# A change to a kernel

A Trainium2 kernel in raw Bass. Each change is traced through the code before it is run; then its result is given, and at the end why.

## The inputs

From the reference program:

~~~python
kernel_name = 'mk_adj_preln_d2_adj_256_de66d6'
_drawn_inputs = setup_inputs
def setup_inputs(seed: int = 0):
    np.random.seed(seed)
    _w = jnp.asarray
    def _rec_inputs():
        import jax
        import jax.numpy as jnp
        _gk = jax.random.key(seed)
        x = -0.0005146 + 1 * jax.random.normal(jax.random.fold_in(_gk, 1), (8, 2048, 256), jnp.float32)
        _w = (1.0 + jnp.arange(2048, dtype=jnp.float32)) ** -0.5
        _w = _w / _w.mean()
        _pij = jnp.clip(0.015625 * _w[:, None] * _w[None, :], 0.0, 1.0)
        _a = jax.random.uniform(jax.random.fold_in(_gk, 2), (8, 2048, 2048)) < _pij
        adj = _a.astype(jnp.int32)
        return x, adj
    x, adj = _rec_inputs()
    def _L0_gnn_setup():
        import jax, jax.numpy as jnp
        import numpy as np
        B, N, C, OUT, S = (4, 2048, 256, 256, 25)
        DENSITY = 0.008
        key = jax.random.key(seed)
        kA, kX, kW = jax.random.split(key, 3)
        A = jax.random.bernoulli(kA, DENSITY, (B, N, N)).astype(jnp.int32)
        X = jax.random.normal(kX, (B, N, C), dtype=jnp.float32)
        W = jax.random.normal(kW, (2 * C, OUT), dtype=jnp.float32) * np.float32(1.0 / np.sqrt(2 * C))
        b = jnp.zeros((OUT,), dtype=jnp.float32)
        return {'A': A, 'X': X, 'W': W, 'b': b}
    _L0_gnn_all = _L0_gnn_setup()
    _L0_gnn_in = {k: v for k, v in _L0_gnn_all.items() if k in ('W', 'b', )}
    del _L0_gnn_all
    def _L1_gnn_setup():
        import jax, jax.numpy as jnp
        import numpy as np
        NEG_BIG = -9000000000000000.0
        ALPHA = 0.2
        key = jax.random.key(seed)
        k1, k2, k3, k4 = jax.random.split(key, 4)
        B, N, Fin, Fout = (8, 2048, 256, 256)
        h = jax.random.normal(k1, (B, N, Fin), dtype=jnp.float32)
        adj = jax.random.randint(k2, (B, N, N), 0, 2, dtype=jnp.int32)
        limW = 1.414 * np.sqrt(6.0 / (Fin + Fout))
        W = jax.random.uniform(k3, (Fin, Fout), jnp.float32, -limW, limW)
        lima = 1.414 * np.sqrt(6.0 / (2 * Fout + 1))
        a = jax.random.uniform(k4, (2 * Fout, 1), jnp.float32, -lima, lima)
        return {'h': h, 'adj': adj, 'W': W, 'a': a}
    _L1_gnn_all = _L1_gnn_setup()
    _L1_gnn_in = {k: v for k, v in _L1_gnn_all.items() if k in ('W', 'a', )}
    del _L1_gnn_all
    return {
        "x": x,
        "adj": adj,
        "L0_gnn_W": _L0_gnn_in["W"],
        "L0_gnn_b": _L0_gnn_in["b"],
        "L1_gnn_W": _L1_gnn_in["W"],
        "L1_gnn_a": _L1_gnn_in["a"],
    }
def setup_inputs(seed=0):
    import zlib
    import numpy as np
    out = dict(_drawn_inputs(seed))
    spreads = {'L0_gnn_b': (0.0, 0.1)}
    factors = {}
    for name, (base, spread) in spreads.items():
        noise = np.random.default_rng([zlib.crc32(name.encode()), seed]).standard_normal(out[name].shape)
        drawn = base * np.exp(spread * noise) if base else spread * noise
        out[name] = jnp.asarray(drawn.astype(out[name].dtype))
    for name, factor in factors.items():
        out[name] = (out[name] * factor).astype(out[name].dtype)
    return out
~~~

## The kernel

This version passes the check below.

~~~python
from contextlib import ExitStack
import concourse.bass as bass
from concourse import mybir
P = 128
GRAPHS, NODES, CH = 8, 2048, 256
PICKS = 25
TILES_PER_GRAPH = NODES // P
TILES = GRAPHS * TILES_PER_GRAPH
TABLE_ROWS = NODES + 1
TABLE_GRAPHS = 3
ZERO_RUN = (TABLE_GRAPHS - 1) * TABLE_ROWS * CH // P
ROUNDS = (PICKS + 7) // 8
GROUP = 8
GROUPS = NODES // GROUP
TOP = 8 * ROUNDS
NORM_LEAD, UPDATE_LAG, MASK_LAG, ATTEND_LAG, MULTIPLY_LAG, RESULT_LAG = 18, 2, 17, 18, 19, 20
LN_EPS = 1e-5
NEWTON_STEPS = 3
ROOT_PARTS = 2 + 3 * NEWTON_STEPS
NORM_PARTS = ROOT_PARTS + 3
KEY_PARTS = 5 + 2 * ROUNDS
ROOT_GUESS = 0x5F3759DF
LEAKY_SLOPE = 0.2
NEG_BIG = -9e15
CHUNKS = NODES // 512
PHASES = [
    (0, 2, "np", "np"),
    (2, 4, "npu", "npu"),
    (4, 16, "npu", "npu"),
    (16, 18, "npu", "npuo"),
    (18, 20, "npuoca", "npuocam"),
    (20, 22, "npuocamr", "npuocamr"),
    (22, 110, "npuocamr", "npuocamr"),
    (110, 128, "puocamr", "puocamr"),
    (128, 130, "uocamr", "uocamr"),
    (130, 132, "ocamr", "oamr"),
    (132, 144, "oamr", "oamr"),
    (144, 146, "oamr", "amr"),
    (146, 148, "mr", "r"),
]
def run_steps(eng, body):
    for first, end, even, odd in PHASES:
        if end - first == 2:
            body(first, 0, even)
            body(first + 1, 1, odd)
            continue
        with eng.Fori(0, (end - first) // 2) as pair:
            body(pair * 2 + first, 0, even)
            body(pair * 2 + (first + 1), 1, odd)
def wait(eng, sem, count):
    if not isinstance(count, int) or count > 0:
        eng.wait_ge(sem, count)
def hold(eng, sem, count):
    eng.wait_ge(sem, count)
    eng.nop(nofuse=True)
def in_slot(tile, slot):
    return (tile - slot) // 2 + 1
def graph_layers(nc, x, adj, w0, b0, w1, a1, out):
    fp32, bf16 = mybir.dt.float32, mybir.dt.bfloat16
    i32, u32 = mybir.dt.int32, mybir.dt.uint32
    ALU = mybir.AluOpType
    ACT = mybir.ActivationFunctionType
    AX = mybir.AxisListType
    x_rows = x.rearrange("g n c -> (g n) c")
    adj_rows = adj.rearrange("g n m -> (g n) m")
    out_rows = out.rearrange("g n c -> (g n) c")
    table = nc.dram_tensor("table", [TABLE_GRAPHS * TABLE_ROWS, CH], fp32, kind="Internal").ap()
    x1_rows = nc.dram_tensor("x1_rows", [GRAPHS * NODES, CH], fp32, kind="Internal").ap()
    def tile_rows(rows, tile):
        return rows[bass.ds(tile * P, P), :]
    def table_tile(tile):
        graph_slot = tile // TILES_PER_GRAPH % TABLE_GRAPHS
        return table[bass.ds(graph_slot * TABLE_ROWS + tile % TILES_PER_GRAPH * P, P), :]
    with ExitStack() as ctx:
        def sb(name, shape, dt=fp32):
            return ctx.enter_context(nc.sbuf_tensor(name, shape, dt))
        def ps(name, shape, dt=fp32):
            return ctx.enter_context(nc.psum_tensor(name, shape, dt))
        def sem(name):
            return ctx.enter_context(nc.semaphore(name))
        def sem2(name):
            return [sem(f"{name}{i}") for i in range(2)]
        ident = sb("ident", [P, P])
        ident_b = sb("ident_b", [P, P], bf16)
        ones = sb("ones", [P, P])
        byte_w = sb("byte_w", [P, P // GROUP], bf16)
        group_base = sb("group_base", [P, GROUPS])
        group_bits = sb("group_bits", [P, TOP, GROUP], i32)
        group_off = sb("group_off", [P, TOP, GROUP], i32)
        table_base = sb("table_base", [P, 9])
        w0_sb = sb("w0_sb", [P, 4, CH])
        b0_sb = sb("b0_sb", [1, CH])
        w1s = sb("w1s", [P, 2, CH + 1])
        wa = sb("wa", [P, 4])
        w2_bc = sb("w2_bc", [P, 2, P])
        ln_stats = sb("ln_stats", [P, NORM_LEAD, 6])
        ln_mv = sb("ln_mv", [P, NORM_LEAD, 2])
        ln_var = sb("ln_var", [P, NORM_LEAD])
        ln_root = sb("ln_root", [P, NORM_LEAD])
        ln_err = sb("ln_err", [P, NORM_LEAD])
        ln_scale = sb("ln_scale", [P, 2, 2])
        ln_shift = sb("ln_shift", [P, 2, 2])
        first_scale = sb("first_scale", [P, NORM_LEAD])
        first_shift = sb("first_shift", [P, NORM_LEAD])
        x_norm = sb("x_norm", [P, 2, CH])
        h_out = sb("h_out", [P, 2, CH])
        adj_pick = sb("adj_pick", [P, NODES], i32)
        is_nbr = sb("is_nbr", [P, NODES], bf16)
        is_nbr_t = sb("is_nbr_t", [P, TILES_PER_GRAPH, P], bf16)
        group_val = sb("group_val", [P, 2, GROUPS])
        top_val = sb("top_val", [P, TOP])
        top_int = sb("top_int", [P, TOP], i32)
        top_col = sb("top_col", [P, TOP], i32)
        nbr_bits = sb("nbr_bits", [P, TOP, GROUP], i32)
        col_keys = sb("col_keys", [P, TOP, GROUP])
        keys = sb("keys", [P, 2, TOP * GROUP])
        top_keys = sb("top_keys", [P, TOP])
        picks = sb("picks", [P, 2, PICKS], u32)
        rows = sb("rows", [P, 2, PICKS * CH])
        x_upd = sb("x_upd", [P, 2, CH])
        h_upd = sb("h_upd", [P, 2, CH])
        agg = sb("agg", [P, CH])
        ha_t = sb("ha_t", [P, 4, P])
        x1 = sb("x1", [P, 2, CH])
        h2 = sb("h2", [P, CH])
        h2_t = sb("h2_t", [P, 2, P])
        wh = sb("wh", [P, 2 * TILES_PER_GRAPH, CH + 1])
        s1 = sb("s1", [P, 2 * TILES_PER_GRAPH])
        s2 = sb("s2", [P, 2 * NODES])
        adj_att = sb("adj_att", [P, NODES], i32)
        off_mask = sb("off_mask", [P, NODES], bf16)
        s2_cur = sb("s2_cur", [P, NODES])
        row_max = sb("row_max", [P, 1])
        e = sb("e", [P, 2, NODES])
        neg_pre = sb("neg_pre", [P, 1])
        neg_max = sb("neg_max", [P, 2])
        prob_t = sb("prob_t", [P, CHUNKS, 4, P])
        inv_sum = sb("inv_sum", [P, 1])
        x1_att = sb("x1_att", [P, 2, CH])
        result = sb("result", [P, 2, CH])
        zeros = wh[:].rearrange("p t c -> p (t c)")[:, 0:ZERO_RUN]
        first_x = rows[:, 0, 0:NORM_LEAD * CH].rearrange("p (t c) -> p t c", c=CH)
        first_h = rows[:, 1, 0:NORM_LEAD * CH].rearrange("p (t c) -> p t c", c=CH)
        a_bc, a_prod = e[:, 0, 0:2 * CH], e[:, 0, 2 * CH:3 * CH]
        ident_zero = e[:, 1, 0:P]
        group_base_i = adj_att[:, 0:GROUPS]
        table_base_i = adj_att[:, GROUPS:GROUPS + 9]
        update_ps = ps("update_ps", [P, 512])
        y_ps, wh_ps, s2_ps = update_ps[:, 0:CH], update_ps[:, 0:CH + 1], update_ps[:, CH + 128:CH + 256]
        nbr_ps = [ps(f"nbr_ps{i}", [P, 8, P], bf16) for i in range(2)]
        byte_ps = ps("byte_ps", [P, 512])
        pt_ps = [ps(f"pt_ps{i}", [P, 4, P]) for i in range(2)]
        att_ps = ps("att_ps", [P, 512])
        weights_loaded, x_first_loaded = sem("weights_loaded"), [sem(f"x_first_loaded{i}") for i in range(3)]
        pool_made, dve_consts_made, wa_made = sem("pool_made"), sem("dve_consts_made"), sem("wa_made")
        ident_made, first_shift_made = sem("ident_made"), sem("first_shift_made")
        zeros_made, zero_stored = sem("zeros_made"), sem("zero_stored")
        x_norm_loaded, adj_pick_loaded, x_upd_loaded = sem2("x_norm_loaded"), sem("adj_pick_loaded"), sem2("x_upd_loaded")
        h_upd_loaded, adj_att_loaded, x1_att_loaded = sem2("h_upd_loaded"), sem("adj_att_loaded"), sem2("x1_att_loaded")
        rows_loaded = sem2("rows_loaded")
        h_stored, x1_stored, result_stored = sem2("h_stored"), sem2("x1_stored"), sem2("result_stored")
        dve_done = sem("dve_done")
        ln_shift_made, h_made = sem("ln_shift_made"), sem("h_made")
        nbr_made, nbr_ps_made, nbr_t_made, byte_made = sem("nbr_made"), sem("nbr_ps_made"), sem("nbr_t_made"), sem("byte_made")
        vals_made, picks_made = sem("vals_made"), sem("picks_made")
        agg_made, ha_ps_made, ha_t_made, y_made = sem("agg_made"), sem("ha_ps_made"), sem("ha_t_made"), sem("y_made")
        x1_made, h2_made, h2_ps_made, h2_t_made = sem("x1_made"), sem("h2_made"), sem("h2_ps_made"), sem("h2_t_made")
        wh_ps_made, s2_made = sem("wh_ps_made"), sem("s2_made")
        s2_cur_made, mask_made, masked_made = sem("s2_cur_made"), sem("mask_made"), sem("masked_made")
        pre_made, neg_max_made, prob_made = sem("pre_made"), sem("neg_max_made"), sem("prob_made")
        pt_ps_made, pt_made, att_made = sem("pt_ps_made"), sem("pt_made"), sem("att_made")
        result_made = sem("result_made")
        block = ctx.enter_context(nc.Block())
        @block.sync
        def _(sp):
            third = NORM_LEAD // 3
            for i, loaded in enumerate(x_first_loaded):
                sp.dma_start(first_x[:, i * third:(i + 1) * third, :],
                             x_rows[i * third * P:(i + 1) * third * P, :].rearrange("(t p) c -> p t c", p=P)
                             ).then_inc(loaded, 16)
            sp.dma_start(adj_pick[:], tile_rows(adj_rows, 0)).then_inc(adj_pick_loaded, 16)
            sp.dma_start(w1s[:, :, 0:CH], w1.rearrange("(k p) o -> p k o", p=P)).then_inc(weights_loaded, 16)
            sp.dma_start(a_bc, a1.rearrange("n a -> a n").broadcast_to([P, 2 * CH])).then_inc(weights_loaded, 16)
            sp.dma_start(w0_sb[:], w0.rearrange("(k p) o -> p k o", p=P)).then_inc(weights_loaded, 16)
            sp.dma_start(b0_sb[:], b0.rearrange("(a n) -> a n", a=1)).then_inc(weights_loaded, 16)
            def store_first():
                sp.wait_ge(zeros_made, 1)
                sp.dma_start(table[NODES:TABLE_ROWS, :], zeros[0:1, 0:CH]).then_inc(zero_stored, 16)
                others = table[TABLE_ROWS:TABLE_GRAPHS * TABLE_ROWS, :].rearrange("r c -> (r c)")
                sp.dma_start(others.rearrange("(p f) -> p f", p=P), zeros).then_inc(zero_stored, 16)
                for tile in range(NORM_LEAD):
                    if tile == TILES_PER_GRAPH:
                        sp.wait_ge(zero_stored, 32)
                        for stored in h_stored:
                            sp.wait_ge(stored, TILES_PER_GRAPH // 2 * 16)
                    sp.wait_ge(h_made, tile + 1)
                    sp.dma_start(table_tile(tile), first_h[:, tile, :]).then_inc(h_stored[tile % 2], 16)
            def step(k, slot, stages):
                nrm, upd, mask, mul = k + NORM_LEAD, k - UPDATE_LAG, k - MASK_LAG, k - MULTIPLY_LAG
                if "p" in stages and not (isinstance(k, int) and k == 0):
                    sp.wait_ge(nbr_made, k)
                    sp.dma_start(adj_pick[:], tile_rows(adj_rows, k)).then_inc(adj_pick_loaded, 16)
                if "o" in stages:
                    wait(sp, mask_made, mask)
                    sp.dma_start(adj_att[:], tile_rows(adj_rows, mask)).then_inc(adj_att_loaded, 16)
                if "u" in stages:
                    wait(sp, x1_made, upd - 1)
                    sp.dma_start(x_upd[:, slot, :], tile_rows(x_rows, upd)).then_inc(x_upd_loaded[slot], 16)
                    wait(sp, ha_ps_made, upd - 1)
                    wait(sp, h_stored[slot], in_slot(upd, slot) * 16)
                    sp.dma_start(h_upd[:, slot, :], table_tile(upd)).then_inc(h_upd_loaded[slot], 16)
                if "n" in stages:
                    wait(sp, h_made, nrm - 1)
                    sp.dma_start(x_norm[:, slot, :], tile_rows(x_rows, nrm)).then_inc(x_norm_loaded[slot], 16)
                if "m" in stages:
                    wait(sp, result_made, mul - 1)
                    wait(sp, x1_stored[1 - slot], in_slot(mul, 1 - slot) * 16)
                    sp.dma_start(x1_att[:, 1 - slot, :], tile_rows(x1_rows, mul)).then_inc(x1_att_loaded[1 - slot], 16)
                if isinstance(k, int) and k == 0:
                    store_first()
            run_steps(sp, step)
            for stored in (*h_stored, *x1_stored, *result_stored):
                sp.wait_ge(stored, TILES // 2 * 16)
            sp.wait_ge(zero_stored, 32)
        @block.gpsimd
        def _(pool):
            pool.memset(ident_zero, 0.0).then_inc(pool_made, 1)
            pool.memset(ones[:], 1.0).then_inc(pool_made, 1)
            pool.memset(byte_w[:], 0.0).then_inc(pool_made, 1)
            pool.iota(group_base_i, [[-GROUPS, GROUPS]], base=GROUPS * GROUPS, channel_multiplier=0).then_inc(pool_made, 1)
            pool.iota(table_base_i, [[0, 3], [TABLE_ROWS, TABLE_GRAPHS]], base=NODES,
                      channel_multiplier=0).then_inc(pool_made, 1)
            pool.iota(group_off[:], [[0, TOP], [1, GROUP]], base=0, channel_multiplier=0).then_inc(pool_made, 1)
            for o in range(GROUP):
                pool.memset(group_bits[:, :, o:o + 1], 1 << (GROUP - 1 - o)).then_inc(pool_made, 1)
            pool.wait_ge(pool_made, 14)
            pool.affine_select(out=ident[:], in_=ident_zero, compare_op=ALU.not_equal, fill=1.0, base=0,
                               pattern=[[-1, P]], channel_multiplier=1).then_inc(pool_made, 1)
            for o in range(GROUP):
                pool.affine_select(out=byte_w[:], in_=byte_w[:], compare_op=ALU.not_equal,
                                   fill=float(1 << (GROUP - 1 - o)), base=-o,
                                   pattern=[[-GROUP, P // GROUP]], channel_multiplier=1).then_inc(pool_made, 1)
                pool.wait_ge(pool_made, 16 + o)
            pool.memset(zeros, 0.0).then_inc(zeros_made, 1)
            pool.wait_ge(zero_stored, 32)
            def step(k, slot, stages):
                if "p" in stages:
                    graph = k // TILES_PER_GRAPH
                    for stored in h_stored:
                        pool.wait_ge(stored, (graph + 1) * (TILES_PER_GRAPH // 2 * 16))
                    if isinstance(k, int) and k == 0:
                        pool.wait_ge(h_made, NORM_LEAD)
                    if isinstance(k, int) and k == 1:
                        for stored in h_stored:
                            pool.wait_ge(stored, NORM_LEAD // 2 * 16)
                    wait(pool, agg_made, k - 1)
                    hold(pool, picks_made, k + 1)
                    for i in range(PICKS):
                        pool.indirect_dma_start(
                            out=rows[:, slot, i * CH:(i + 1) * CH], out_offset=None, in_=table,
                            in_offset=bass.IndirectOffsetOnAxis(ap=picks[:, slot, i:i + 1], axis=0),
                        ).then_inc(rows_loaded[slot], 16)
            run_steps(pool, step)
        @block.vector
        def _(dve):
            dones = [0]
            def done(instruction):
                instruction.then_inc(dve_done, 1)
                dones[0] += 1
                return dones[0]
            def after(count):
                dve.wait_ge(dve_done, count)
            def restart():
                after(dones[0])
                dve.sem_clear(dve_done)
                dones[0] = 0
            def norm_root(part, scale, columns):
                var, root, err = ln_var[:, columns], ln_root[:, columns], ln_err[:, columns]
                if part == 0:
                    return dve.tensor_scalar(var, ln_mv[:, columns, 1], LN_EPS, None, ALU.add)
                if part == 1:
                    return dve.tensor_scalar(root.bitcast(i32), var.bitcast(i32), -0.5, float(ROOT_GUESS),
                                             ALU.mult, ALU.add)
                if part % 3 == 2:
                    return dve.tensor_tensor(err, root, root, ALU.mult)
                if part % 3 == 0:
                    return dve.scalar_tensor_tensor(err, err, -0.5, var, ALU.mult, ALU.mult)
                return dve.scalar_tensor_tensor(scale if part == ROOT_PARTS - 1 else root, err, 1.5, root,
                                                ALU.add, ALU.mult)
            for tile in range(NORM_LEAD):
                if tile % (NORM_LEAD // 3) == 0:
                    dve.wait_ge(x_first_loaded[tile // (NORM_LEAD // 3)], 16)
                last = dve.bn_stats(ln_stats[:, tile, :], first_x[:, tile, :])
            done(last)
            dve.wait_ge(pool_made, 23)
            dve.tensor_copy(group_base[:], group_base_i).then_inc(dve_consts_made, 1)
            dve.tensor_copy(table_base[:], table_base_i).then_inc(dve_consts_made, 1)
            dve.tensor_copy(ident_b[:], ident[:]).then_inc(dve_consts_made, 1)
            dve.wait_ge(dve_consts_made, 3)
            restart()
            def first_norm():
                for tile in range(NORM_LEAD):
                    last = dve.bn_aggr(ln_mv[:, tile, :], ln_stats[:, tile, :])
                after(done(last))
                for part in range(ROOT_PARTS):
                    after(done(norm_root(part, first_scale[:], slice(0, NORM_LEAD))))
                dve.scalar_tensor_tensor(first_shift[:], ln_mv[:, :, 0], -1.0, first_scale[:], ALU.mult,
                                         ALU.mult).then_inc(first_shift_made, 1)
            def weight_constants():
                dve.wait_ge(weights_loaded, 64)
                for half in range(2):
                    for k in range(2):
                        n = 2 * half + k
                        after(done(dve.tensor_tensor(a_prod, w1s[:, k, 0:CH], a_bc[:, half * CH:(half + 1) * CH], ALU.mult)))
                        after(done(dve.tensor_reduce(out=wa[:, n:n + 1], in_=a_prod, axis=AX.X, op=ALU.add)))
                for k in range(2):
                    dve.tensor_copy(w1s[:, k, CH:CH + 1], wa[:, k:k + 1]).then_inc(dve_consts_made, 1)
                    dve.tensor_scalar(w2_bc[:, k, :], ones[:], wa[:, 2 + k:3 + k], None,
                                      ALU.mult).then_inc(dve_consts_made, 1)
                dve.wait_ge(zero_stored, 32)
                dve.memset(wh[:, :, CH:CH + 1], 1.0).then_inc(dve_consts_made, 1)
                dve.wait_ge(dve_consts_made, 8)
            def step(k, slot, stages):
                nrm, upd, mask = k + NORM_LEAD, k - UPDATE_LAG, k - MASK_LAG
                att, res = k - ATTEND_LAG, k - RESULT_LAG
                if "p" in stages:
                    wait(dve, nbr_ps_made, k * 2)
                    dve.wait_ge(adj_pick_loaded, (k + 1) * 16)
                    dve.tensor_scalar(is_nbr[:], adj_pick[:], 0, None, ALU.not_equal).then_inc(nbr_made, 1)
                if isinstance(k, int) and k == 0:
                    first_norm()
                def maximum(part):
                    quarter = slice(part * CH // 4, (part + 1) * CH // 4)
                    return dve.tensor_reduce(
                        out=agg[:, quarter], in_=rows[:, slot, :].rearrange("p (k c) -> p c k", c=CH)[:, quarter, :],
                        axis=AX.X, op=ALU.max)
                def group_round(part):
                    n = part // 2
                    eight, now, then = top_val[:, 8 * n:8 * n + 8], group_val[:, n % 2, :], group_val[:, 1 - n % 2, :]
                    if part % 2 == 0:
                        return done(dve.max(eight, now))
                    return done(dve.match_replace(then, eight, now, 0.0))
                def make_mask():
                    dve.wait_ge(adj_att_loaded, (mask + 1) * 16)
                    wait(dve, masked_made, mask)
                    dve.tensor_scalar(off_mask[:], adj_att[:], 0, NEG_BIG, ALU.is_le,
                                      ALU.mult).then_inc(mask_made, 1)
                if "u" in stages:
                    dve.wait_ge(rows_loaded[slot], in_slot(upd, slot) * (PICKS * 16))
                    wait(dve, ha_ps_made, upd)
                    for part in range(3):
                        maximum(part)
                    maximum(3).then_inc(agg_made, 1)
                if "p" in stages:
                    dve.wait_ge(byte_made, k + 1)
                    based = done(dve.scalar_tensor_tensor(group_val[:, 1, :], byte_ps[:, 0:GROUPS], 0.0, group_base[:],
                                                          ALU.is_gt, ALU.mult))
                if "p" in stages:
                    after(based)
                    dve.tensor_tensor(group_val[:, 0, :], group_val[:, 1, :], byte_ps[:, 0:GROUPS],
                                      ALU.add).then_inc(vals_made, 1)
                if "a" in stages:
                    dve.wait_ge(mask_made, att + 1)
                    wait(dve, pt_ps_made, (att - 1) * CHUNKS)
                    if "c" in stages:
                        dve.wait_ge(s2_cur_made, att + 1)
                    dve.nop(nofuse=True)
                    dve.tensor_tensor_reduce(out=e[:, slot, :], in0=s2_cur[:], in1=off_mask[:], scale=1.0,
                                             scalar=-3.0e38, op0=ALU.add, op1=ALU.max,
                                             accum_out=row_max[:]).then_inc(masked_made, 1)
                if "p" in stages:
                    hold(dve, vals_made, k + 1)
                    grouped = group_round(0)
                if "o" in stages:
                    make_mask()
                if "p" in stages:
                    after(grouped)
                    grouped = group_round(1)
                if "a" in stages:
                    dve.wait_ge(masked_made, att + 1)
                    pre = done(dve.tensor_scalar(neg_pre[:], row_max[:], s1[:, bass.ds(att % (2 * TILES_PER_GRAPH), 1)],
                                                 -1.0, ALU.add, ALU.mult))
                if "r" in stages:
                    dve.wait_ge(att_made, res + 1)
                    inv = done(dve.reciprocal(inv_sum[:], att_ps[:, CH:CH + 1]))
                if "p" in stages:
                    after(grouped)
                    grouped = group_round(2)
                if "n" in stages:
                    dve.wait_ge(x_norm_loaded[slot], in_slot(nrm - NORM_LEAD, slot) * 16)
                    wait(dve, h_made, nrm - 1)
                    stats = done(dve.bn_stats(ln_stats[:, 0, :], x_norm[:, slot, :]))
                if "p" in stages:
                    after(grouped)
                    grouped = group_round(3)
                if "r" in stages:
                    dve.wait_ge(x1_att_loaded[slot], in_slot(res, slot) * 16)
                    wait(dve, result_stored[slot], (in_slot(res, slot) - 1) * 16)
                    after(inv)
                    dve.scalar_tensor_tensor(result[:, slot, :], att_ps[:, 0:CH], inv_sum[:], x1_att[:, slot, :],
                                             ALU.mult, ALU.add).then_inc(result_made, 1)
                if "p" in stages:
                    for part in range(4, 2 * ROUNDS - 1):
                        after(grouped)
                        grouped = group_round(part)
                if "u" in stages:
                    dve.wait_ge(y_made, upd + 1)
                    dve.wait_ge(x_upd_loaded[slot], in_slot(upd, slot) * 16)
                    wait(dve, x1_stored[slot], (in_slot(upd, slot) - 1) * 16)
                    dve.scalar_tensor_tensor(x1[:, slot, :], y_ps, 0.0, x_upd[:, slot, :], ALU.max,
                                             ALU.add).then_inc(x1_made, 1)
                    wait(dve, h2_made, upd - 1)
                def leaky():
                    dve.wait_ge(pre_made, att + 1)
                    dve.scalar_tensor_tensor(e[:, slot, :], e[:, slot, :], LEAKY_SLOPE, e[:, slot, :], ALU.mult, ALU.max)
                    wait(dve, prob_made, att - 1)
                    after(pre)
                    dve.scalar_tensor_tensor(neg_max[:, slot:slot + 1], neg_pre[:], LEAKY_SLOPE, neg_pre[:], ALU.mult,
                                             ALU.min).then_inc(neg_max_made, 1)
                c = slice(0 if "n" in stages else 1, 2 if "u" in stages else 1)
                last_norm = last_key = 0
                def norm_part(part):
                    if part == 0:
                        if "u" not in stages:
                            return stats
                        dve.wait_ge(x1_made, upd + 1)
                        return done(dve.bn_stats(ln_stats[:, 1, :], x1[:, slot, :]))
                    after(last_norm)
                    if part == 1:
                        if "n" in stages:
                            last = dve.bn_aggr(ln_mv[:, 0, :], ln_stats[:, 0, :])
                        if "u" in stages:
                            last = dve.bn_aggr(ln_mv[:, 1, :], ln_stats[:, 1, :])
                        return done(last)
                    if part < NORM_PARTS - 1:
                        return done(norm_root(part - 2, ln_scale[:, slot, c], c))
                    dve.scalar_tensor_tensor(ln_shift[:, slot, c], ln_mv[:, c, 0], -1.0, ln_scale[:, slot, c],
                                             ALU.mult, ALU.mult).then_inc(ln_shift_made, 1)
                def key_part(part):
                    wide = [P, TOP, GROUP]
                    after(last_key)
                    if part == 0:
                        return done(dve.tensor_copy(top_int[:], top_val[:]))
                    if part == 1:
                        return done(dve.tensor_scalar(top_col[:], top_int[:], 8, 3, ALU.logical_shift_right,
                                                      ALU.logical_shift_left))
                    if part == 2:
                        return done(dve.tensor_tensor(nbr_bits[:], top_int[:].unsqueeze(2).broadcast_to(wide),
                                                      group_bits[:], ALU.bitwise_and))
                    if part == 3:
                        return done(dve.tensor_tensor(col_keys[:], top_col[:].unsqueeze(2).broadcast_to(wide),
                                                      group_off[:], ALU.subtract))
                    if part == 4:
                        return done(dve.scalar_tensor_tensor(
                            keys[:, 0, :], nbr_bits[:].rearrange("p t o -> p (t o)"), 0,
                            col_keys[:].rearrange("p t o -> p (t o)"), ALU.not_equal, ALU.mult))
                    if part < KEY_PARTS - 1:
                        n = (part - 5) // 2
                        eight, now, then = top_keys[:, 8 * n:8 * n + 8], keys[:, n % 2, :], keys[:, 1 - n % 2, :]
                        if part % 2 == 1:
                            return done(dve.max(eight, now))
                        return done(dve.match_replace(then, eight, now, 0.0))
                    dve.tensor_scalar(picks[:, slot, :], top_keys[:, 0:PICKS], -1.0,
                                      table_base[:, bass.ds(k // TILES_PER_GRAPH, 1)], ALU.mult,
                                      ALU.add).then_inc(picks_made, 1)
                if "p" in stages:
                    last_key = grouped
                for part in range(max(NORM_PARTS, KEY_PARTS)):
                    if part < KEY_PARTS and "p" in stages:
                        last_key = key_part(part)
                    if part < NORM_PARTS and ("n" in stages or "u" in stages):
                        last_norm = norm_part(part)
                    if part == 0 and "a" in stages:
                        leaky()
                if isinstance(k, int) and k == 0:
                    weight_constants()
                restart()
            run_steps(dve, step)
        @block.scalar
        def _(act):
            def first_tiles():
                act.wait_ge(first_shift_made, 1)
                for tile in range(NORM_LEAD):
                    act.activation(first_h[:, tile, :], first_x[:, tile, :], ACT.Relu,
                                   bias=first_shift[:, tile:tile + 1],
                                   scale=first_scale[:, tile:tile + 1]).then_inc(h_made, 1)
            def step(k, slot, stages):
                nrm, upd, att = k + NORM_LEAD, k - UPDATE_LAG, k - ATTEND_LAG
                mul, res = k - MULTIPLY_LAG, k - RESULT_LAG
                if "p" in stages:
                    for half in range(2):
                        act.wait_ge(nbr_ps_made, k * 2 + half + 1)
                        if half == 0:
                            wait(act, byte_made, k)
                        act.activation(is_nbr_t[:, 8 * half:8 * half + 8, :], nbr_ps[half][:],
                                       ACT.Copy).then_inc(nbr_t_made, 1)
                if isinstance(k, int) and k == 0:
                    first_tiles()
                if "c" in stages:
                    graph = att // TILES_PER_GRAPH
                    act.wait_ge(s2_made, (graph + 1) * TILES_PER_GRAPH)
                    wait(act, masked_made, att)
                    act.activation(s2_cur[:], s2[:, bass.ds(graph % 2 * NODES, NODES)],
                                   ACT.Copy).then_inc(s2_cur_made, 1)
                def copy_chunk(q):
                    act.wait_ge(pt_ps_made, mul * CHUNKS + q + 1)
                    if q == 0:
                        wait(act, att_made, mul)
                    act.activation(prob_t[:, q, :, :], pt_ps[q % 2][:], ACT.Copy).then_inc(pt_made, 1)
                def add_s1():
                    act.wait_ge(masked_made, att + 1)
                    act.activation(e[:, slot, :], e[:, slot, :], ACT.Identity,
                                   bias=s1[:, bass.ds(att % (2 * TILES_PER_GRAPH), 1)]).then_inc(pre_made, 1)
                if "u" in stages:
                    act.wait_ge(ha_ps_made, upd + 1)
                    wait(act, y_made, upd)
                    act.activation(ha_t[:].rearrange("p j n -> p (j n)"), update_ps[:], ACT.Copy).then_inc(ha_t_made, 1)
                if "u" not in stages and "a" in stages:
                    add_s1()
                if "m" in stages:
                    copy_chunk(0)
                    copy_chunk(1)
                if "u" in stages and "a" in stages:
                    add_s1()
                if "m" in stages:
                    copy_chunk(2)
                    copy_chunk(3)
                if "a" in stages:
                    act.wait_ge(neg_max_made, att + 1)
                    act.activation(e[:, slot, :], e[:, slot, :], ACT.Exp,
                                   bias=neg_max[:, slot:slot + 1]).then_inc(prob_made, 1)
                if "r" in stages:
                    act.wait_ge(result_made, res + 1)
                    act.dma_start(tile_rows(out_rows, res), result[:, slot, :]).then_inc(result_stored[slot], 16)
                if "u" in stages:
                    act.wait_ge(ln_shift_made, k + 1)
                    wait(act, h2_ps_made, upd)
                    act.activation(h2[:], x1[:, slot, :], ACT.Relu, bias=ln_shift[:, slot, 1:2],
                                   scale=ln_scale[:, slot, 1:2]).then_inc(h2_made, 1)
                    act.dma_start(tile_rows(x1_rows, upd), x1[:, slot, :]).then_inc(x1_stored[slot], 16)
                    act.wait_ge(h2_ps_made, upd + 1)
                    wait(act, wh_ps_made, upd)
                    act.activation(h2_t[:].rearrange("p j n -> p (j n)"), update_ps[:, 0:2 * P],
                                   ACT.Copy).then_inc(h2_t_made, 1)
                if "n" in stages:
                    act.wait_ge(ln_shift_made, k + 1)
                    wait(act, h_stored[slot], (in_slot(nrm, slot) - 1) * 16)
                    act.activation(h_out[:, slot, :], x_norm[:, slot, :], ACT.Relu, bias=ln_shift[:, slot, 0:1],
                                   scale=ln_scale[:, slot, 0:1]).then_inc(h_made, 1)
                    act.wait_ge(h_made, nrm + 1)
                    act.dma_start(table_tile(nrm), h_out[:, slot, :]).then_inc(h_stored[slot], 16)
                if "u" in stages:
                    place = upd % (2 * TILES_PER_GRAPH)
                    act.wait_ge(wh_ps_made, upd + 1)
                    act.activation(wh[:, bass.ds(place, 1), 0:CH], wh_ps[:, 0:CH], ACT.Copy)
                    act.activation(s1[:, bass.ds(place, 1)], wh_ps[:, CH:CH + 1], ACT.Copy)
                    act.activation(s2[:, bass.ds(place * P, P)], s2_ps, ACT.Copy).then_inc(s2_made, 1)
            run_steps(act, step)
        @block.tensor
        def _(pe):
            pe.wait_ge(pool_made, 23)
            pe.wait_ge(dve_consts_made, 3)
            def step(k, slot, stages):
                upd, mul = k - UPDATE_LAG, k - MULTIPLY_LAG
                if isinstance(k, int) and k == UPDATE_LAG:
                    pe.wait_ge(weights_loaded, 64)
                    pe.wait_ge(dve_consts_made, 8)
                if "p" in stages:
                    pe.wait_ge(nbr_made, k + 1)
                    for half in range(2):
                        wait(pe, nbr_t_made, (k - 1) * 2 + half + 1)
                        for j in range(8):
                            col = (8 * half + j) * P
                            last = pe.transpose(nbr_ps[half][:, j, :], is_nbr[:, col:col + P], ident_b[:])
                        last.then_inc(nbr_ps_made, 1)
                    wait(pe, vals_made, k)
                    pe.wait_ge(nbr_t_made, k * 2 + 2)
                    width = P // GROUP
                    for j in range(TILES_PER_GRAPH):
                        last = pe.matmul(byte_ps[:, j * width:(j + 1) * width], is_nbr_t[:, j, :], byte_w[:],
                                         start=True, stop=True)
                    last.then_inc(byte_made, 1)
                def transpose_chunk(q):
                    wait(pe, pt_made, mul * CHUNKS + q - 1)
                    for j in range(4):
                        col = (4 * q + j) * P
                        last = pe.transpose(pt_ps[q % 2][:, j, :], e[:, 1 - slot, col:col + P], ident[:])
                    last.then_inc(pt_ps_made, 1)
                def multiply_chunk(q):
                    pe.wait_ge(pt_made, mul * CHUNKS + q + 1)
                    for j in range(4):
                        node_tile = 4 * q + j
                        place = mul // TILES_PER_GRAPH % 2 * TILES_PER_GRAPH + node_tile
                        last = pe.matmul(att_ps[:, 0:CH + 1], prob_t[:, q, j, :], wh[:, bass.ds(place, 1), :],
                                         start=node_tile == 0, stop=node_tile == TILES_PER_GRAPH - 1)
                    if q == CHUNKS - 1:
                        last.then_inc(att_made, 1)
                if "m" in stages:
                    pe.wait_ge(prob_made, mul + 1)
                    transpose_chunk(0)
                    transpose_chunk(1)
                if "u" in stages:
                    wait(pe, s2_made, upd)
                    pe.wait_ge(h_upd_loaded[slot], in_slot(upd, slot) * 16)
                    pe.wait_ge(agg_made, upd + 1)
                    for j in range(4):
                        half = (h_upd[:, slot, :] if j < 2 else agg[:])[:, j % 2 * P:(j % 2 + 1) * P]
                        last = pe.transpose(update_ps[:, j * P:(j + 1) * P], half, ident[:])
                    last.then_inc(ha_ps_made, 1)
                    pe.wait_ge(ha_t_made, upd + 1)
                    for j in range(4):
                        pe.matmul(y_ps, ha_t[:, j, :], w0_sb[:, j, :], start=j == 0, stop=False)
                    pe.matmul(y_ps, ones[0:1, :], b0_sb[:], start=False, stop=True).then_inc(y_made, 1)
                if "m" in stages:
                    transpose_chunk(2)
                    wait(pe, result_made, mul)
                    multiply_chunk(0)
                    transpose_chunk(3)
                    multiply_chunk(1)
                    multiply_chunk(2)
                    multiply_chunk(3)
                if "u" in stages:
                    pe.wait_ge(h2_made, upd + 1)
                    for j in range(2):
                        last = pe.transpose(update_ps[:, j * P:(j + 1) * P], h2[:, j * P:(j + 1) * P], ident[:])
                    last.then_inc(h2_ps_made, 1)
                    pe.wait_ge(h2_t_made, upd + 1)
                    for j in range(2):
                        pe.matmul(wh_ps, h2_t[:, j, :], w1s[:, j, :], start=j == 0, stop=j == 1)
                    for j in range(2):
                        last = pe.matmul(s2_ps, w2_bc[:, j, :], h2_t[:, j, :], start=j == 0, stop=j == 1)
                    last.then_inc(wh_ps_made, 1)
            run_steps(pe, step)
_INS = ["x", "adj", "L0_gnn_W", "L0_gnn_b", "L1_gnn_W", "L1_gnn_a"]
def kernel(**inputs):
    import numpy as np
    import concourse.bacc as bacc
    from concourse.bass_utils import run_bass_kernel_spmd
    nc = bacc.Bacc("TRN2", target_bir_lowering=False, num_devices=1)
    arrays, args = {}, []
    for name in _INS:
        array = np.ascontiguousarray(inputs[name])
        arrays[name] = array
        args.append(nc.dram_tensor(name, array.shape, mybir.dt.from_np(array.dtype), kind="ExternalInput").ap())
    out = nc.dram_tensor("out", (GRAPHS, NODES, CH), mybir.dt.float32, kind="ExternalOutput").ap()
    graph_layers(nc, *args, out)
    ran = run_bass_kernel_spmd(nc, [arrays], core_ids=[0])
    return ran.results[0]["out"]
~~~

## The check

Each version is built for the chip and then run in the instruction-level simulator with its race detector on. The run must end, and the outputs must be finite and agree with the reference within bounds. A version can fail by a data race, a semaphore race, a deadlock, NaN or inf, wrong values, a read of memory that it has not written, or a refusal by the build. The simulator fills memory that was never written with NaN and refuses most reads of bytes that still belong to an earlier tile.

## Change 1, to the kernel above

~~~diff
--- before.py
+++ after.py
@@ -8,7 +8,7 @@
 TILES = GRAPHS * TILES_PER_GRAPH
 TABLE_ROWS = NODES + 1
 TABLE_GRAPHS = 3
-ZERO_RUN = (TABLE_GRAPHS - 1) * TABLE_ROWS * CH // P
+ZERO_RUN = TABLE_ROWS * CH // P
 ROUNDS = (PICKS + 7) // 8
 GROUP = 8
 GROUPS = NODES // GROUP
@@ -24,10 +24,10 @@
 NEG_BIG = -9e15
 CHUNKS = NODES // 512
 PHASES = [
-    (0, 2, "np", "np"),
-    (2, 4, "npu", "npu"),
-    (4, 16, "npu", "npu"),
-    (16, 18, "npu", "npuo"),
+    (0, 2, "npf", "npf"),
+    (2, 4, "npfuh", "npfuh"),
+    (4, 16, "npfuh", "npfuh"),
+    (16, 18, "npuh", "npuho"),
     (18, 20, "npuoca", "npuocam"),
     (20, 22, "npuocamr", "npuocamr"),
     (22, 110, "npuocamr", "npuocamr"),
@@ -65,6 +65,7 @@
     adj_rows = adj.rearrange("g n m -> (g n) m")
     out_rows = out.rearrange("g n c -> (g n) c")
     table = nc.dram_tensor("table", [TABLE_GRAPHS * TABLE_ROWS, CH], fp32, kind="Internal").ap()
+    first_table = nc.dram_tensor("first_table", [TABLE_ROWS, CH], fp32, kind="Internal").ap()
     x1_rows = nc.dram_tensor("x1_rows", [GRAPHS * NODES, CH], fp32, kind="Internal").ap()
     def tile_rows(rows, tile):
         return rows[bass.ds(tile * P, P), :]
@@ -154,7 +155,7 @@
         weights_loaded, x_first_loaded = sem("weights_loaded"), [sem(f"x_first_loaded{i}") for i in range(3)]
         pool_made, dve_consts_made, wa_made = sem("pool_made"), sem("dve_consts_made"), sem("wa_made")
         ident_made, first_shift_made = sem("ident_made"), sem("first_shift_made")
-        zeros_made, zero_stored = sem("zeros_made"), sem("zero_stored")
+        zeros_made, zero_row_stored, zero_stored = sem("zeros_made"), sem("zero_row_stored"), sem("zero_stored")
         x_norm_loaded, adj_pick_loaded, x_upd_loaded = sem2("x_norm_loaded"), sem("adj_pick_loaded"), sem2("x_upd_loaded")
         h_upd_loaded, adj_att_loaded, x1_att_loaded = sem2("h_upd_loaded"), sem("adj_att_loaded"), sem2("x1_att_loaded")
         rows_loaded = sem2("rows_loaded")
@@ -179,22 +180,21 @@
                              x_rows[i * third * P:(i + 1) * third * P, :].rearrange("(t p) c -> p t c", p=P)
                              ).then_inc(loaded, 16)
             sp.dma_start(adj_pick[:], tile_rows(adj_rows, 0)).then_inc(adj_pick_loaded, 16)
-            sp.dma_start(w1s[:, :, 0:CH], w1.rearrange("(k p) o -> p k o", p=P)).then_inc(weights_loaded, 16)
-            sp.dma_start(a_bc, a1.rearrange("n a -> a n").broadcast_to([P, 2 * CH])).then_inc(weights_loaded, 16)
-            sp.dma_start(w0_sb[:], w0.rearrange("(k p) o -> p k o", p=P)).then_inc(weights_loaded, 16)
-            sp.dma_start(b0_sb[:], b0.rearrange("(a n) -> a n", a=1)).then_inc(weights_loaded, 16)
-            def store_first():
+            def first_transfers():
                 sp.wait_ge(zeros_made, 1)
-                sp.dma_start(table[NODES:TABLE_ROWS, :], zeros[0:1, 0:CH]).then_inc(zero_stored, 16)
-                others = table[TABLE_ROWS:TABLE_GRAPHS * TABLE_ROWS, :].rearrange("r c -> (r c)")
-                sp.dma_start(others.rearrange("(p f) -> p f", p=P), zeros).then_inc(zero_stored, 16)
+                for tables_row in (first_table[NODES:TABLE_ROWS, :], table[2 * TABLE_ROWS - 1:2 * TABLE_ROWS, :]):
+                    sp.dma_start(tables_row, zeros[0:1, 0:CH]).then_inc(zero_row_stored, 16)
                 for tile in range(NORM_LEAD):
-                    if tile == TILES_PER_GRAPH:
-                        sp.wait_ge(zero_stored, 32)
-                        for stored in h_stored:
-                            sp.wait_ge(stored, TILES_PER_GRAPH // 2 * 16)
                     sp.wait_ge(h_made, tile + 1)
-                    sp.dma_start(table_tile(tile), first_h[:, tile, :]).then_inc(h_stored[tile % 2], 16)
+                    rows_to = tile_rows(first_table, tile) if tile < TILES_PER_GRAPH else table_tile(tile)
+                    sp.dma_start(rows_to, first_h[:, tile, :]).then_inc(h_stored[tile % 2], 16)
+                sp.dma_start(w1s[:, :, 0:CH], w1.rearrange("(k p) o -> p k o", p=P)).then_inc(weights_loaded, 16)
+                sp.dma_start(a_bc, a1.rearrange("n a -> a n").broadcast_to([P, 2 * CH])).then_inc(weights_loaded, 16)
+                sp.dma_start(w0_sb[:], w0.rearrange("(k p) o -> p k o", p=P)).then_inc(weights_loaded, 16)
+                sp.dma_start(b0_sb[:], b0.rearrange("(a n) -> a n", a=1)).then_inc(weights_loaded, 16)
+                for graph in (0, 2):
+                    slot_rows = table[graph * TABLE_ROWS:(graph + 1) * TABLE_ROWS, :].rearrange("r c -> (r c)")
+                    sp.dma_start(slot_rows.rearrange("(p f) -> p f", p=P), zeros).then_inc(zero_stored, 16)
             def step(k, slot, stages):
                 nrm, upd, mask, mul = k + NORM_LEAD, k - UPDATE_LAG, k - MASK_LAG, k - MULTIPLY_LAG
                 if "p" in stages and not (isinstance(k, int) and k == 0):
@@ -208,7 +208,8 @@
                     sp.dma_start(x_upd[:, slot, :], tile_rows(x_rows, upd)).then_inc(x_upd_loaded[slot], 16)
                     wait(sp, ha_ps_made, upd - 1)
                     wait(sp, h_stored[slot], in_slot(upd, slot) * 16)
-                    sp.dma_start(h_upd[:, slot, :], table_tile(upd)).then_inc(h_upd_loaded[slot], 16)
+                    h_rows = tile_rows(first_table, upd) if "h" in stages else table_tile(upd)
+                    sp.dma_start(h_upd[:, slot, :], h_rows).then_inc(h_upd_loaded[slot], 16)
                 if "n" in stages:
                     wait(sp, h_made, nrm - 1)
                     sp.dma_start(x_norm[:, slot, :], tile_rows(x_rows, nrm)).then_inc(x_norm_loaded[slot], 16)
@@ -217,7 +218,7 @@
                     wait(sp, x1_stored[1 - slot], in_slot(mul, 1 - slot) * 16)
                     sp.dma_start(x1_att[:, 1 - slot, :], tile_rows(x1_rows, mul)).then_inc(x1_att_loaded[1 - slot], 16)
                 if isinstance(k, int) and k == 0:
-                    store_first()
+                    first_transfers()
             run_steps(sp, step)
             for stored in (*h_stored, *x1_stored, *result_stored):
                 sp.wait_ge(stored, TILES // 2 * 16)
@@ -242,14 +243,16 @@
                                    pattern=[[-GROUP, P // GROUP]], channel_multiplier=1).then_inc(pool_made, 1)
                 pool.wait_ge(pool_made, 16 + o)
             pool.memset(zeros, 0.0).then_inc(zeros_made, 1)
-            pool.wait_ge(zero_stored, 32)
             def step(k, slot, stages):
                 if "p" in stages:
                     graph = k // TILES_PER_GRAPH
                     for stored in h_stored:
                         pool.wait_ge(stored, (graph + 1) * (TILES_PER_GRAPH // 2 * 16))
                     if isinstance(k, int) and k == 0:
+                        pool.wait_ge(zero_row_stored, 32)
                         pool.wait_ge(h_made, NORM_LEAD)
+                    if isinstance(k, int) and k == TILES_PER_GRAPH:
+                        pool.wait_ge(zero_stored, 32)
                     if isinstance(k, int) and k == 1:
                         for stored in h_stored:
                             pool.wait_ge(stored, NORM_LEAD // 2 * 16)
@@ -257,7 +260,8 @@
                     hold(pool, picks_made, k + 1)
                     for i in range(PICKS):
                         pool.indirect_dma_start(
-                            out=rows[:, slot, i * CH:(i + 1) * CH], out_offset=None, in_=table,
+                            out=rows[:, slot, i * CH:(i + 1) * CH], out_offset=None,
+                            in_=first_table if "f" in stages else table,
                             in_offset=bass.IndirectOffsetOnAxis(ap=picks[:, slot, i:i + 1], axis=0),
                         ).then_inc(rows_loaded[slot], 16)
             run_steps(pool, step)
@@ -317,8 +321,6 @@
                     dve.tensor_copy(w1s[:, k, CH:CH + 1], wa[:, k:k + 1]).then_inc(dve_consts_made, 1)
                     dve.tensor_scalar(w2_bc[:, k, :], ones[:], wa[:, 2 + k:3 + k], None,
                                       ALU.mult).then_inc(dve_consts_made, 1)
-                dve.wait_ge(zero_stored, 32)
-                dve.memset(wh[:, :, CH:CH + 1], 1.0).then_inc(dve_consts_made, 1)
                 dve.wait_ge(dve_consts_made, 8)
             def step(k, slot, stages):
                 nrm, upd, mask = k + NORM_LEAD, k - UPDATE_LAG, k - MASK_LAG
@@ -474,6 +476,9 @@
                         leaky()
                 if isinstance(k, int) and k == 0:
                     weight_constants()
+                if isinstance(k, int) and k == 1:
+                    dve.wait_ge(zero_stored, 32)
+                    dve.memset(wh[:, :, CH:CH + 1], 1.0).then_inc(dve_consts_made, 1)
                 restart()
             run_steps(dve, step)
         @block.scalar
@@ -487,6 +492,8 @@
             def step(k, slot, stages):
                 nrm, upd, att = k + NORM_LEAD, k - UPDATE_LAG, k - ATTEND_LAG
                 mul, res = k - MULTIPLY_LAG, k - RESULT_LAG
+                if isinstance(k, int) and k == UPDATE_LAG:
+                    act.wait_ge(zero_stored, 32)
                 if "p" in stages:
                     for half in range(2):
                         act.wait_ge(nbr_ps_made, k * 2 + half + 1)
~~~

### Trace

1. The diff, in order.
   - `ZERO_RUN` falls from 2·2049·256/128 = 8196 to 4098 elements per partition.
   - `PHASES` gains "f" for k 0..15 and "h" for k 2..17.
   - A new DRAM tensor `first_table` [2049, 256] and a new semaphore `zero_row_stored` are added.
   - SP: the weight loads move behind the first h stores. Two zero rows are stored, tiles 0..15 go to `first_table`, and the waits at tile 16 are gone. Slots 0 and 2 of `table` are zeroed last, on `zero_stored`.
   - SP: the `h_upd` load picks its table by "h".
   - Pool: the early `zero_stored` wait goes. `zero_row_stored` is waited for at k = 0 and `zero_stored` at k = 16. The gather picks its table by "f".
   - DVE: the `zero_stored` wait and the `wh` ones memset leave `weight_constants` and go to the end of step 1.
   - ACT: `zero_stored` is waited for at k = 2.

2. Shapes of the zero run. `wh` has 32·257 = 8224 elements per partition, so 4098 fit. 128·4098 = 524544 = 2049·256, exactly one table slot. The two slices are rows 0..2048 and 4098..6146, both inside the 6147 rows. Sizes close.

3. Who writes the rows under each new name? Graph 0 picks use table base 2048, so they index 0..2048. `first_table` receives tiles 0..15 (rows 0..2047) and the zero row 2048. Graph 1 uses base 4097 and its zero row is 2·2049−1 = 4097, which is stored. Tiles 16 and 17 go to `table_tile`, rows 2049 onward in slot 1. "f" covers k 0..15, one graph of gathers. "h" covers upd 0..15. k = 16 and k = 2 both lie in unrolled phases, so the `isinstance(k, int)` tests fire. Slot 2 is first stored by ACT at k = 14 (nrm = 32), after its wait at k = 2. Indices are consistent.

4. Can the late weight loads starve anyone? SP issues them after `h_made` reaches 18. ACT supplies that from `first_tiles` after `first_shift_made`, which DVE gives in `first_norm`, early in step 0. DVE asks for `weights_loaded` 64 only in `weight_constants`, at the end of step 0. SP does not wait on DVE after that point inside step 0. No cycle arises here.

5. The waits that went with the removed block at tile 16. Earlier SP held until both `h_stored` were 128 before issuing tile 16. Now tiles 0, 2, …, 16 all add 16 to `h_stored[0]`, up to 144, with nothing between. Pool at k = 0 waits `(graph + 1) * (TILES_PER_GRAPH // 2 * 16)` = 128. Can 128 be reached with part of tile 14 missing? The Trainium skill's DMA page says two DMAs in flight on one semaphore can fill each other's counts, since each engine increments as its own share lands. So tile 16's early increments can stand in for tile 14's. `hold(pool, picks_made, k + 1)` adds no storage wait, and the 144 wait comes only at k = 1, after the k = 0 gathers. This is a possible fault in ordering, dependent on schedule.

6. On SP: at k = 2 it waits `h_stored[slot]` for 16, with nine stores of its own on that count, and it no longer has its own earlier 128 wait. That wait is reached only if step 2 runs.

7. The moved memset: count `dve_consts_made`. Before the steps, `group_base`, `table_base` and `ident_b` each add 1, and `dve.wait_ge(dve_consts_made, 3)` is met. Inside `weight_constants`, `for k in range(2)` issues a `tensor_copy(w1s[:, k, CH:CH + 1], …)` and a `tensor_scalar(w2_bc[:, k, :], …)`, each adding 1: 3 + 2·2 = 7.

8. The next line kept as context is `dve.wait_ge(dve_consts_made, 8)`. In the old code the `wh` memset gave the eighth increment just before it. Is there another source of an eighth? The other uses of the name are `pe.wait_ge(dve_consts_made, 3)` and `pe.wait_ge(dve_consts_made, 8)`, both waits. Pool increments `pool_made` and `zeros_made`; ACT and SP never touch `dve_consts_made`. The only remaining increment is the memset under `k == 1`.

9. That memset is on the same vector stream, after `weight_constants()` at k = 0, after `restart()` and after all of step 1. The vector stream must pass the wait for 8 to reach it, and the semaphore stands at 7. The engine pages describe VectorE as a strict FIFO, and the wait precedes the memset in the program, so no reordering helps. The wait is never met.

10. Consequences. DVE finishes the picks for k = 0 and then stops. `nbr_made` stays at 1, so PE stops at `pe.wait_ge(nbr_made, 2)`, SP at `sp.wait_ge(nbr_made, 1)` passes once and then waits for 2 at k = 2, and Pool waits at `picks_made` 2. ACT waits at `nbr_ps_made` 3. All five streams stay blocked.

11. Remaining places. The ones column 256 of each `wh` tile overlaps the zero run, and the step 1 memset waits for `zero_stored` 32. The row stores read only elements 0..255 of partition 0, disjoint from column 256. `zeros[0:1, 0:CH]` is later overwritten by ACT at upd 0, behind gathers that follow `zero_row_stored`. The step 1 memset and ACT's write lie beyond the stop.

12. Weighing. Two faults stand: the shared count on `h_stored` at 128, which depends on how stores land and could be reported as a semaphore race while step 0 runs, and the wait for 8 against 7 increments, which no schedule satisfies. The second is certain and halts the kernel at the end of step 0. The forecast is a deadlock on the vector engine, with a semaphore race as the chief alternative.

Verdict before the run: it deadlocks (chance of passing: 2 in 100).

### Result

The version failed with a semaphore race.

~~~text
SemaphoreRace: Pool (I-769) waits for semaphore $124 h_stored0 >= 128, which can be met by SP (I-62) (incremented it to 16), SP (I-66) (incremented it to 32), SP (I-70) (incremented it to 48), SP (I-74) (incremented it to 64), SP (I-78) (incremented it to 80), SP (I-82) (incremented it to 96), SP (I-86) (incremented it to 112), SP (I-90) (incremented it to 128) and also by SP (I-66) (incremented it to 32), SP (I-70) (incremented it to 48), SP (I-74) (incremented it to 64), SP (I-78) (incremented it to 80), SP (I-82) (incremented it to 96), SP (I-86) (incremented it to 112), SP (I-90) (incremented it to 128), SP (I-94) (incremented it to 144): on hardware the wait may pass after either.
~~~

## Trying a fix

Step 5 found it: Pool (I-769) at `k = 0` waits for `h_stored0` at 128, and SP (I-94), tile 16's store, can supply a counted share. Restoring SP's wait cures this; the patch mends steps 7 to 9's deadlock too.

~~~diff
--- before.py
+++ after.py
@@ -186,4 +186,7 @@
                     sp.dma_start(tables_row, zeros[0:1, 0:CH]).then_inc(zero_row_stored, 16)
                 for tile in range(NORM_LEAD):
+                    if tile == TILES_PER_GRAPH:
+                        for stored in h_stored:
+                            sp.wait_ge(stored, TILES_PER_GRAPH // 2 * 16)
                     sp.wait_ge(h_made, tile + 1)
                     rows_to = tile_rows(first_table, tile) if tile < TILES_PER_GRAPH else table_tile(tile)
@@ -322,5 +325,5 @@
                     dve.tensor_scalar(w2_bc[:, k, :], ones[:], wa[:, 2 + k:3 + k], None,
                                       ALU.mult).then_inc(dve_consts_made, 1)
-                dve.wait_ge(dve_consts_made, 8)
+                dve.wait_ge(dve_consts_made, 7)
             def step(k, slot, stages):
                 nrm, upd, mask = k + NORM_LEAD, k - UPDATE_LAG, k - MASK_LAG
~~~

Tiles 16 and 17 are now issued only after both `h_stored` counts reach 128, so neither Pool's wait nor SP's later waits can borrow from them. The vector wait matches its seven increments, and the memset still supplies PE's eighth. SP's new waits depend only on its own stores, so they close no cycle. The chief remaining risk is a hidden race around the split tables or the zero run, whose traced orderings appear complete. Chance of passing: 88 in 100.

The patched version passed the check.

The run confirms the two hunks together; neither was tested alone, and the patched version was not run on a chip. The hold cures the race while keeping the split tables and the late zeroing. It gives up the overlap of tiles 16 and 17, and of the weight loads queued behind them, with earlier stores still landing.

## Why change 1 failed

Where its engine does not already know enough increments to meet a wait, an equal increment that the wait does not count is safe only when ordered after the wait or after the counted increments. Tile 16's store was ordered after neither; SP's removed hold had put it after the counted stores. DMA completions fill shared counts by the Trainium skill's DMA page, by which a chip could gather stale rows (not run). Separately, a wait needs its full count from increments that can precede it.

The trace in hindsight. Step 5 found the reported fault but closed it as "dependent on schedule", and step 12 ranked the deadlock first. Step 12 granted that the race could be reported while step 0 runs, but left out how the race detector judges: by whether other increments can meet a wait, not by whether they do in one run. Pool's first wait at `k = 0` needs nothing from DVE beyond `first_norm`, whereas the stop at `dve.wait_ge(dve_consts_made, 8)` comes only at the end of DVE's step 0. The race was due first.

Steps 7 to 9 hold by the count, and the patched version's wait for 7 fits it, though no run shows that hang. Step 11 is false where it says that column 256 of each `wh` tile overlaps the zero run: the zero run of 4098 elements covers column 256 of `wh` tiles 0..14 only, since that of tile 15 is element 15·257 + 256 = 4111. The wait for `zero_stored` 32 before the memset covers the overlap either way.

To carry over. When a hold between increments of one semaphore is removed, check for every wait on it that is not already met by increments its engine knows that each increment it does not count is ordered after the wait or after the increments it counts, and rank such a race by when its wait is reached, ahead of a hang that comes later.
